# A change to a kernel

A Trainium2 kernel in Tile for eight cores. Each change is traced through the code before it is run; then its result is given, and at the end why.

## The inputs

From the reference program:

~~~python
kernel_name = 'mk_flamingo_gated_d1_seqx_r4_28e059'
~~~

The reference program's inputs, by name, type and shape, before any split over the cores:

~~~text
x: bfloat16 [16, 256, 512]
ctx_2048: bfloat16 [16, 256, 512]
g_xattn: bfloat16 [1]
g_ffn: bfloat16 [1]
L0_xattn_time_decay: bfloat16 [512]
L0_xattn_time_first: bfloat16 [512]
L0_ffn_router: bfloat16 [512, 8]
L0_ffn_w_up_gate: bfloat16 [8, 512, 704]
L0_ffn_w_down: bfloat16 [8, 352, 512]
L0_ffn_shared_w_up_gate: bfloat16 [512, 2816]
L0_ffn_shared_w_down: bfloat16 [1408, 512]
~~~

## The kernel

This version passes the check below.

~~~python
from concourse import bass, mybir
from concourse.masks import make_identity
from concourse.libnrt import TRN2_NUM_CORES_PER_NODE, PhysicalAddress, get_dma_mask_from_physical, logical_to_physical_core_id
AF = mybir.ActivationFunctionType
ALU = mybir.AluOpType
AX = mybir.AxisListType
F32 = mybir.dt.float32
BF = mybir.dt.bfloat16
U32 = mybir.dt.uint32
I32 = mybir.dt.int32
P = 128
D = 512
T = 256
E = 8
I = 352
J = 1408
CAP = 1280.0
SHIFT = 20.0
W = 130
NT = 15
NS = 12
NODE = TRN2_NUM_CORES_PER_NODE
def routes(node_id_4):
    phys = [logical_to_physical_core_id(lg, node_id_4, trn_type="TRN2") for lg in range(NODE)]
    return {phys[lg]: (lg % 8, phys[lg - lg % 8]) for lg in range(NODE)}
def input_shard_spec():
    c = ("core_a", "core_b", "hbm")
    return {"x": (c, None, None), "ctx_2048": (c, None, None)}
def kernel(tc, ins, outs):
    nc = tc.nc
    out = outs[0]
    pid = nc.partition_id()
    groups = [list(range(8))]
    with (
        tc.sbuf_pool(name="const", bufs=1) as cp,
        tc.sbuf_pool(name="wts", bufs=1) as wp,
        tc.sbuf_pool(name="wk", bufs=1) as sp,
        tc.sbuf_pool(name="wk2", bufs=2) as sp2,
        tc.sbuf_pool(name="wk4", bufs=3) as sp4,
        tc.psum_pool(name="ps", bufs=2) as pp,
    ):
        ep_cm = tc.sbuf_pool(name='early', bufs=1)
        ep = ep_cm.__enter__()
        x_sb = ep.tile([P, 4, D], BF, name="x_sb")
        v_sb = ep.tile([P, 4, D], BF, name="v_sb")
        td = cp.tile([P, 4], BF, name="td")
        tf = cp.tile([P, 4], BF, name="tf")
        gg = cp.tile([P, 2], BF, name="gg")
        rt = cp.tile([P, 4, E], BF, name="rt")
        for h in range(2):
            nc.sync.dma_start(out=x_sb[:, h, :], in_=ins["x"][0, h * P:(h + 1) * P, :])
        nc.sync.dma_start(out=td[:], in_=ins["L0_xattn_time_decay"][:].rearrange("(c p) -> p c", p=P))
        nc.sync.dma_start(out=tf[:], in_=ins["L0_xattn_time_first"][:].rearrange("(c p) -> p c", p=P))
        nc.sync.dma_start(out=x_sb[:, 2:4, :], in_=ins["x"][1].rearrange("(h p) d -> p h d", p=P))
        for b in range(2):
            nc.sync.dma_start(out=v_sb[:, 2 * b:2 * b + 2, :], in_=ins["ctx_2048"][b].rearrange("(h p) d -> p h d", p=P))
        nc.sync.dma_start(out=gg[:, 0:1], in_=ins["g_xattn"][:].unsqueeze(0).broadcast_to([P, 1]))
        nc.sync.dma_start(out=gg[:, 1:2], in_=ins["g_ffn"][:].unsqueeze(0).broadcast_to([P, 1]))
        nc.sync.dma_start(out=rt[:], in_=ins["L0_ffn_router"].rearrange("(c p) e -> p c e", p=P))
        wsu = wp.tile([P, 4, 2 * J], BF, name="wsu")
        for c in range(4):
            nc.sync.dma_start(out=wsu[:, c, :], in_=ins["L0_ffn_shared_w_up_gate"][c * P:(c + 1) * P, :])
        wsd = wp.tile([P, 11, D], BF, name="wsd")
        WU = 4 * 2 * I
        weu = wp.tile([P, E * WU], BF, name="weu")
        wed = wp.tile([P, E * 3 * D], BF, name="wed")
        xnd = nc.dram_tensor("xnd", [4 * P, D], BF)
        obuf = nc.dram_tensor("obuf", [NT * P, D], BF)
        loads = []
        for e in range(E):
            w3 = e * 3 * D
            for dst, src in ((weu[:, e * WU:(e + 1) * WU].rearrange("p (c m) -> p c m", c=4),
                              ins["L0_ffn_w_up_gate"][e].rearrange("(c p) m -> p c m", p=P)),
                             (wed[:, w3:w3 + 2 * D].rearrange("p (c d) -> p c d", c=2),
                              ins["L0_ffn_w_down"][e, 0:256, :].rearrange("(c p) d -> p c d", p=P)),
                             (wed[0:96, w3 + 2 * D:w3 + 3 * D], ins["L0_ffn_w_down"][e, 256:352, :])):
                loads.append(nc.sync.dma_start(out=dst, in_=src).ins)
        loads.append(nc.sync.dma_start(out=wsd[:], in_=ins["L0_ffn_shared_w_down"].rearrange("(c p) d -> p c d", p=P)).ins)
        nc.scalar.preload_act_table_set("natural_log_exp_and_others")
        nosync = mybir.DependencyInfo(mybir.DependencyClass.NoSync, mybir.DependencyReason.DATA)
        tp_cm = tc.sbuf_pool(name='tmp', bufs=2)
        tp = tp_cm.__enter__()
        zz = cp.tile([P, D], BF, name="zz")
        nc.vector.memset(zz[:], 0.0)
        idf = cp.tile([P, P], F32, name="idf")
        make_identity(nc, idf[:])
        idb = cp.tile([P, P], BF, name="idb")
        make_identity(nc, idb[:])
        epst = cp.tile([P, 1], F32, name="epst")
        nc.gpsimd.memset(epst[:], 1e-5)
        mh = cp.tile([P, 4], F32, name="mh")
        nc.gpsimd.memset(mh[:], -0.5)
        EEs = [tp.tile([P, 2, 2, 4, W], BF, name="EE") for b in range(2)]
        for EE in EEs:
            nc.gpsimd.memset(EE[:, :, :, :, 0:1], 0.0)
        ew = cp.tile([P, 4], F32, name="ew")
        nc.scalar.activation(ew[:], td[:], AF.Exp)
        nc.scalar.activation(ew[:], ew[:], AF.Exp, scale=-1.0)
        uab = cp.tile([P, 2, 4], F32, name="uab")
        nc.gpsimd.tensor_scalar(uab[:, 0, :], tf[:], -1.0, 0.0, op0=ALU.mult, op1=ALU.min)
        nc.gpsimd.tensor_scalar(uab[:, 1, :], tf[:], 0.0, None, op0=ALU.min)
        AB = cp.tile([P, 2, 4], F32, name="AB")
        ab_exp = nc.scalar.activation(AB[:], uab[:], AF.Exp)
        EW = ep.tile([P, 2, 4, W], F32, name="EW")
        for h in range(2):
            nc.gpsimd.tensor_copy(EW[:, h], ew[:].unsqueeze(2).broadcast_to([P, 4, W]))
            nc.gpsimd.memset(EW[:, h, :, 0:3 - h], 0.0)
        dg = ep.tile([P, 2, 4, P], BF, name="dg")
        for c in range(4):
            for j in range(2):
                nc.gpsimd.tensor_scalar(dg[:, j, c, :], idb[:], AB[:, j, c:c + 1], None, op0=ALU.mult)
        ltri = cp.tile([P, 8, 8], F32, name="ltri")
        nc.gpsimd.memset(ltri[:], 1.0)
        nc.gpsimd.affine_select(out=ltri[:], in_=ltri[:], pattern=[[1, 8], [-1, 8]], compare_op=ALU.is_gt,
                                fill=0.0, base=0, channel_multiplier=0)
        tri = cp.tile([P, P], BF, name="tri")
        nc.gpsimd.memset(tri[:], 1.0)
        nc.gpsimd.affine_select(out=tri[:], in_=tri[:], pattern=[[1, P]], compare_op=ALU.is_gt,
                                fill=0.0, base=0, channel_multiplier=-1)
        ones = cp.tile([P, P], BF, name="ones")
        nc.gpsimd.memset(ones[:], 1.0)
        iota8 = cp.tile([P, 8], F32, name="iota8")
        nc.gpsimd.iota(iota8[:], pattern=[[1, 8]], base=0, channel_multiplier=0, allow_small_or_imprecise_dtypes=True)
        iota16 = cp.tile([P, 16], F32, name="iota16")
        nc.gpsimd.iota(iota16[:], pattern=[[1, 16]], base=0, channel_multiplier=0, allow_small_or_imprecise_dtypes=True)
        iotap = cp.tile([P, 1], F32, name="iotap")
        nc.gpsimd.iota(iotap[:], pattern=[[0, 1]], base=0, channel_multiplier=1, allow_small_or_imprecise_dtypes=True)
        thr = cp.tile([P, 8, 4], F32, name="thr")
        nc.gpsimd.iota(thr[:], pattern=[[0, 8], [128, 4]], base=0, channel_multiplier=0, allow_small_or_imprecise_dtypes=True)
        ttc = cp.tile([P, 4, 2, 16], F32, name="ttc")
        nc.gpsimd.iota(ttc[:], pattern=[[1, 4], [0, 2], [0, 16]], base=0, channel_multiplier=0, allow_small_or_imprecise_dtypes=True)
        io1 = cp.tile([P, P], F32, name="io1")
        nc.gpsimd.iota(io1[:], pattern=[[1, P]], base=0, channel_multiplier=0, allow_small_or_imprecise_dtypes=True)
        iota128 = cp.tile([P, P], BF, name="iota128")
        nc.gpsimd.tensor_copy(iota128[:], io1[:])
        NX = 4
        Xb = [cp.tile([P, D], BF, name="Xb%d" % i) for i in range(NX)]
        for X in Xb:
            nc.gpsimd.memset(X[:], 0.0)
        x2 = sp.tile([P, 4, D], F32, name="x2")
        xnr = sp.tile([P, 4, D], BF, name="xnr")
        xnT = sp.tile([P, 4, 512], BF, name="xnT")
        lg = sp.tile([P, 4, E], F32, name="lg")
        hT = sp.tile([P, 11, 512], BF, name="hT")
        tg = cp.tile([P, 2], F32, name="tg")
        sync = mybir.DependencyInfo(mybir.DependencyClass.Sync, mybir.DependencyReason.DATA)
        def load_after(i, inst):
            tc.add_manual_dep(loads[i], inst.name, sync, reason="weights needed later")
        chain, pchain, achain = [], [], []
        def ordered(ch):
            def add(bi):
                if ch:
                    tc.add_manual_dep(bi.ins, ch[-1].name, nosync, reason="order of the WKV steps")
                ch.append(bi.ins)
                return bi
            return add
        dve, pool, act = ordered(chain), ordered(pchain), ordered(achain)
        achain.append(ab_exp.ins)
        last_exp = []
        warm = pp.tile([P, D], F32, name="warm", tag="pd")
        def keep_warm(n, after=None):
            for i in range(n):
                m = nc.tensor.matmul(warm[:], lhsT=zz[:, 0:P], rhs=zz[:], start=True, stop=True)
                if after is not None:
                    tc.add_manual_dep(m.ins, after.name, nosync, reason="between the WKV steps")
        mvs, rss, ks, vTs, vts, kTs, kms = [], [], [], [], [], {}, []
        for b in range(2):
            mvs.append(cp.tile([P, 2, 2], F32, name="mva%d" % b))
            rss.append(cp.tile([P, 2], F32, name="rsa%d" % b))
            ks.append(ks[0] if b else ep.tile([P, 2, D], F32, name="k_sb"))
            kms.append(cp.tile([P, 4], F32, name="km%d" % b))
            vTs.append(tp.tile([P, 4, T], BF, name="vs"))
        def ln_bn(b, h):
            st = sp2.tile([P, 6], F32, name="sta")
            dve(nc.vector.bn_stats(st[:], x_sb[:, 2 * b + h, :]))
            nc.vector.bn_aggr(mvs[b][:, h, :], st[:])
        def ln_rs(b):
            act(nc.scalar.activation(rss[b][:], mvs[b][:, :, 1], AF.Ln, bias=epst[:]))
            act(nc.scalar.activation(rss[b][:], rss[b][:], AF.Exp, scale=-0.5))
        def ln_k(b, h):
            dve(nc.vector.tensor_scalar(ks[b][:, h, :], x_sb[:, 2 * b + h, :], mvs[b][:, h, 0:1], rss[b][:, h:h + 1],
                                        op0=ALU.subtract, op1=ALU.mult))
        def ln_k_act(b, h):
            nm = sp2.tile([P, 1], F32, name="nma")
            dve(nc.vector.scalar_tensor_tensor(nm[:], mvs[b][:, h, 0:1], -1.0, rss[b][:, h:h + 1], op0=ALU.mult, op1=ALU.mult))
            act(nc.scalar.activation(ks[b][:, h, :], x_sb[:, 2 * b + h, :], AF.Identity, bias=nm[:], scale=rss[b][:, h:h + 1]))
        def v_t(b):
            vT = pp.tile([P, 4, T], BF, name="vT", tag="pa")
            for c in range(4):
                for h in range(2):
                    t = nc.tensor.transpose(vT[:, c, h * P:(h + 1) * P], v_sb[:, 2 * b + h, c * P:(c + 1) * P], idb[:])
            vts.append(vT)
            return t.ins
        def v_copy(b):
            act(nc.scalar.copy(vTs[b][:], vts[b][:]))
        def k_t(b):
            for cc in range(2):
                kTs[b, cc] = pp.tile([P, 2, 2, P], F32, name="kT", tag="pb" if b == 0 else "pc")
            for cc in range(2):
                for h in range(2):
                    for c2 in range(2):
                        c = 2 * cc + c2
                        t = nc.tensor.transpose(kTs[b, cc][:, c2, h, :], ks[b][:, h, c * P:(c + 1) * P], idf[:])
            return t.ins
        def k_max(b, cc):
            sl = slice(2 * cc, 2 * cc + 2)
            dve(nc.vector.tensor_reduce(kms[b][:, sl], kTs[b, cc][:].rearrange("p c h t -> p c (h t)"), axis=AX.X, op=ALU.max))
            dve(nc.vector.tensor_scalar(kms[b][:, sl], kms[b][:, sl], -1.0, SHIFT, op0=ALU.mult, op1=ALU.add))
        def k_exp(b, cc):
            for c2 in range(2):
                c = 2 * cc + c2
                last_exp.append(act(nc.scalar.activation(EEs[b][:, :, 0, c, 2:W], kTs[b, cc][:, c2], AF.Exp, bias=kms[b][:, c:c + 1])).ins)
        def wkv_ev(b, h):
            (dve if (b, h) == (0, 0) else pool)((nc.vector if (b, h) == (0, 0) else nc.gpsimd).tensor_mul(EEs[b][:, h, 1, :, 2:W], EEs[b][:, h, 0, :, 2:W], vTs[b][:, :, h * P:(h + 1) * P]))
        Ss, nds, xs, rs_ = {}, {}, {}, {}
        first_nd, up_mm = {}, []
        def wkv_scan(tt, a):
            b, h = tt // 2, tt % 2
            EE = EEs[b]
            src = EE[:, 0, a, :, 2:3] if h == 0 else Ss[tt - 1][:, a, :, W - 1:W]
            dve(nc.vector.tensor_copy(EE[:, h, a, :, 1:2], src))
            if a == 0:
                Ss[tt] = tp.tile([P, 2, 4, W], BF, name="S")
            S = Ss[tt]
            dve(nc.vector.tensor_tensor_scan(S[:, a].rearrange("p c t -> p (c t)"), EW[:, h].rearrange("p c t -> p (c t)"),
                                             EE[:, h, a].rearrange("p c t -> p (c t)"), 0.0, op0=ALU.mult, op1=ALU.add))
            ps = nds[tt, a] = pp.tile([P, D], F32, name="nd%d" % a, tag="pb")
            for c in range(4):
                m = nc.tensor.matmul(ps[:, c * P:(c + 1) * P], lhsT=S[:, a, c, 1:W - 1], rhs=dg[:, 0, c, :], start=True, stop=False)
                if c == 0:
                    first_nd[tt, a] = m.ins
                t = nc.tensor.matmul(ps[:, c * P:(c + 1) * P], lhsT=EE[:, h, a, c, 2:W], rhs=dg[:, 1, c, :], start=False, stop=True)
            if a == 0:
                r = rs_[tt] = tp.tile([P, D], F32, name="r")
                act(nc.scalar.activation(r[:], ps[:], AF.Ln))
                last_exp.append(act(nc.scalar.activation(r[:], r[:], AF.Exp, scale=-1.0)).ins)
            return t.ins
        def wkv_y(tt):
            r = rs_[tt]
            y = tp.tile([P, D], F32, name="y")
            dve(nc.vector.scalar_tensor_tensor(y[:], nds[tt, 1][:], tg[:, 0:1], r[:], op0=ALU.mult, op1=ALU.mult))
            if tt in (0, 3):
                dve(nc.vector.tensor_add(x2[:, tt, :], y[:], x_sb[:, tt, :]))
            else:
                pool(nc.gpsimd.tensor_add(x2[:, tt, :], y[:], x_sb[:, tt, :]))
        def wkv_bn(tt):
            mv = sp.tile([P, 1, 2], F32, name="mvb%d" % tt)
            st = sp2.tile([P, 6], F32, name="stb")
            dve(nc.vector.bn_stats(st[:], x2[:, tt, :]))
            dve(nc.vector.bn_aggr(mv[:, 0, :], st[:]))
            rs = sp.tile([P, 1], F32, name="rsb%d" % tt)
            dve(nc.vector.tensor_scalar_add(rs[:], mv[:, 0, 1:2], 1e-5))
            pool(nc.gpsimd.tensor_tensor(rs[:], rs[:], mh[:, 0:1], op=ALU.pow))
            xs[tt] = (mv, rs)
        def wkv_fin(tt):
            mv, rs = xs[tt]
            if tt in (0, 1, 3):
                xn = dve(nc.vector.tensor_scalar(xnr[:, tt, :], x2[:, tt, :], mv[:, 0, 0:1], rs[:], op0=ALU.subtract, op1=ALU.mult))
                if tt == 3:
                    load_after(3 * 5, xn.ins)
            else:
                nm = sp2.tile([P, 1], F32, name="nmb")
                dve(nc.vector.scalar_tensor_tensor(nm[:], mv[:, 0, 0:1], -1.0, rs[:], op0=ALU.mult, op1=ALU.mult))
                act(nc.scalar.activation(xnr[:, tt, :], x2[:, tt, :], AF.Identity, bias=nm[:], scale=rs[:]))
            nc.gpsimd.dma_start(out=xnd[tt * P:(tt + 1) * P, :], in_=xnr[:, tt, :])
            xT = pp.tile([P, 4, P], BF, name="xT", tag="pa")
            for c in range(4):
                nc.tensor.transpose(xT[:, c, :], xnr[:, tt, c * P:(c + 1) * P], idb[:])
            nc.scalar.copy(xnT[:, :, tt * P:(tt + 1) * P], xT[:])
            lp = pp.tile([P, E], F32, name="lp", tag="pa")
            for c in range(4):
                nc.tensor.matmul(lp[:], lhsT=xnT[:, c, tt * P:(tt + 1) * P], rhs=rt[:, c, :], start=(c == 0), stop=(c == 3))
            nc.vector.tensor_copy(lg[:, tt, :], lp[:])
        def shared_up(tt, groups=((0, 4), (4, 4), (8, 3))):
            for j0, n in groups:
                gp = pp.tile([P, 4, P], F32, name="gp", tag="pc")
                up = pp.tile([P, 4, P], F32, name="up", tag="pd")
                for dst, off in ((gp, 0), (up, J)):
                    for j in range(n):
                        for c in range(4):
                            m = nc.tensor.matmul(dst[:, j, :], lhsT=wsu[:, c, off + (j0 + j) * P:off + (j0 + j + 1) * P],
                                             rhs=xnT[:, c, tt * P:(tt + 1) * P], start=(c == 0), stop=(c == 3))
                            up_mm.append(m.ins)
                late = tt == 0 or (tt == 1 and j0 < 8)
                if late:
                    gc = sp.tile([P, 4, P], BF, name="gc%d_%d" % (tt, j0))
                    nc.scalar.copy(gc[:, 0:n, :], gp[:, 0:n, :])
                    gp = gc
                sg = sp2.tile([P, 4, P], BF, name="sg")
                si = nc.scalar.activation(sg[:, 0:n, :], gp[:, 0:n, :], AF.Silu)
                for le in last_exp[-1:]:
                    tc.add_manual_dep(si.ins, le.name, mybir.DependencyInfo(mybir.DependencyClass.NoSync, mybir.DependencyReason.DATA),
                                  reason="one activation table switch")
                hs = hT[:, j0:j0 + n, tt * P:(tt + 1) * P]
                if tt < 2:
                    nc.scalar.copy(hs, up[:, 0:n, :])
                    nc.gpsimd.tensor_mul(hs, sg[:, 0:n, :], hs)
                else:
                    m = nc.vector.tensor_mul(hs, sg[:, 0:n, :], up[:, 0:n, :])
                    tc.add_manual_dep(m.ins, xi_done[0].name, nosync, reason="the routed tiles wait for the slots")
        tail = ordered([])
        def shared_down(tt, dst):
            dp = pp.tile([P, D], F32, name="dp", tag="pb")
            for j in range(11):
                nc.tensor.matmul(dp[:], lhsT=hT[:, j, tt * P:(tt + 1) * P], rhs=wsd[:, j, :], start=(j == 0), stop=(j == 10))
            if dst is not None:
                tail(nc.vector.scalar_tensor_tensor(dst, dp[:], tg[:, 1:2], x2[:, tt, :], op0=ALU.mult, op1=ALU.add))
            return dp
        keep_warm(10)
        ln_bn(0, 0)
        ln_bn(0, 1)
        ln_rs(0)
        ln_k_act(0, 1)
        ln_k(0, 0)
        k_t(0)
        t = v_t(0)
        keep_warm(6, t)
        ln_bn(1, 0)
        ln_bn(1, 1)
        v_copy(0)
        ln_rs(1)
        for cc in range(2):
            k_max(0, cc)
            k_exp(0, cc)
        ln_k_act(1, 0)
        ln_k_act(1, 1)
        t = wkv_scan(0, 0)
        k_t(1)
        v_t(1)
        keep_warm(2, t)
        tq = cp.tile([P, 2], F32, name="tq")
        dve(nc.vector.tensor_scalar(tq[:], gg[:], 15.0, -15.0, op0=ALU.min, op1=ALU.max))
        act(nc.scalar.activation(tq[:], tq[:], AF.Exp, scale=2.0))
        v_copy(1)
        wkv_ev(0, 0)
        t = wkv_scan(0, 1)
        keep_warm(15, t)
        dve(nc.vector.tensor_scalar_add(tq[:], tq[:], 1.0))
        k_max(1, 0)
        k_exp(1, 0)
        dve(nc.vector.reciprocal(tq[:], tq[:]))
        dve(nc.vector.tensor_scalar(tg[:], tq[:], -2.0, 1.0, op0=ALU.mult, op1=ALU.add))
        wkv_ev(0, 1)
        wkv_y(0)
        wkv_bn(0)
        k_max(1, 1)
        k_exp(1, 1)
        wkv_fin(0)
        wkv_scan(1, 0)
        wkv_scan(1, 1)
        wkv_ev(1, 0)
        wkv_scan(2, 0)
        wkv_y(1)
        wkv_scan(2, 1)
        wkv_ev(1, 1)
        wkv_bn(1)
        wkv_scan(3, 0)
        wkv_fin(1)
        wkv_y(2)
        wkv_scan(3, 1)
        wkv_bn(2)
        wkv_y(3)
        wkv_fin(2)
        wkv_bn(3)
        wkv_fin(3)
        tp_cm.__exit__(None, None, None)
        ep_cm.__exit__(None, None, None)
        xi_done = []
        rp_cm = tc.sbuf_pool(name='rcv', bufs=1)
        rp = rp_cm.__enter__()
        m8 = sp.tile([P, 4, 8], F32, name="m8")
        i8 = sp.tile([P, 4, 8], U32, name="i8")
        TX = sp.tile([P, 4, 2, 3, 8], BF, name="TX")
        A = TX[:, :, :, 2, :]
        As = sp.tile([P, 4, 8], BF, name="As")
        C = sp.tile([P, 4, 8], F32, name="C")
        pr = sp.tile([P, 4, 2, 8], F32, name="pr")
        rk = sp.tile([P, 4, 2], F32, name="rk")
        P1 = sp.tile([P, 4, 2, P], BF, name="P1")
        cnt = sp.tile([P, 8], F32, name="cnt")
        ix = pp.tile([P, 3, 8], F32, name="ix", tag="pb")
        for t0, t1 in ((0, 2), (2, 4)):
            n = t1 - t0
            g = slice(t0, t1)
            for tt in range(t0, t1):
                nc.vector.max(m8[:, tt, :], lg[:, tt, :])
                nc.vector.max_index(i8[:, tt, :], m8[:, tt, :], lg[:, tt, :])
            nc.vector.tensor_tensor(A[:, g], iota8[:].unsqueeze(1).unsqueeze(1).broadcast_to([P, n, 2, 8]),
                                    i8[:, g, 0:2].unsqueeze(3).broadcast_to([P, n, 2, 8]), op=ALU.is_equal)
            nc.vector.tensor_add(As[:, g], A[:, g, 0, :], A[:, g, 1, :])
            cps = pp.tile([P, 3, 8], F32, name="cps", tag="pa")
            for i, tt in enumerate(range(t0, t1)):
                for t2 in range(tt):
                    nc.tensor.matmul(cps[:, i, :], lhsT=ones[:], rhs=As[:, t2, :], start=(t2 == 0), stop=False)
                nc.tensor.matmul(cps[:, i, :], lhsT=tri[:], rhs=As[:, tt, :], start=(tt == 0), stop=True)
            if t1 == 4:
                for tt in range(4):
                    nc.tensor.matmul(cps[:, 2, :], lhsT=ones[:], rhs=As[:, tt, :], start=(tt == 0), stop=(tt == 3))
            nc.vector.tensor_scalar(TX[:, g, :, 0, :], A[:, g], iotap[:], None, op0=ALU.mult)
            nc.vector.tensor_tensor(TX[:, g, :, 1, :], A[:, g], ttc[:, g, :, 0:8], op=ALU.mult)
            nc.vector.tensor_mul(pr[:, g], A[:, g], cps[:, 0:n, :].unsqueeze(2).broadcast_to([P, n, 2, 8]))
            nc.vector.tensor_reduce(rk[:, g], pr[:, g], axis=AX.X, op=ALU.add)
            for tt in range(t0, t1):
                for k in range(2):
                    nc.vector.tensor_scalar(P1[:, tt, k, :], iota128[:], rk[:, tt, k:k + 1], None, op0=ALU.is_equal)
                    nc.tensor.matmul(ix[:], lhsT=P1[:, tt, k, :], rhs=TX[:, tt, k], start=(tt + k == 0), stop=(tt + k == 4))
            nc.vector.tensor_copy(C[:, g], cps[:, 0:n, :])
            if t1 == 4:
                nc.vector.tensor_copy(cnt[:], cps[:, 2, :])
        def slot_tokens(ix, n, name):
            xa = sp.tile([P, 8], F32, name="xa" + name)
            xb = sp.tile([P, 8], F32, name="xb" + name)
            xl = sp.tile([P, 8], F32, name="xl" + name)
            xi = sp.tile([P, 8], I32, name="xi" + name)
            nc.vector.tensor_copy(xl[:, 0:n], ix[:, 0])
            nc.vector.scalar_tensor_tensor(xa[:, 0:n], ix[:, 1], 128.0, xl[:, 0:n], op0=ALU.mult, op1=ALU.add)
            nc.vector.tensor_scalar(xb[:, 0:n], ix[:, 2], -65536.0, 65536.0, op0=ALU.mult, op1=ALU.add)
            return nc.vector.tensor_add(xi[:, 0:n], xa[:, 0:n], xb[:, 0:n]), xi
        last, xi_a = slot_tokens(ix, 8, "a")
        xi_done.append(last.ins)
        g4 = sp.tile([P, 8, 3], F32, name="g4")
        nt = sp.tile([P, 8], F32, name="nt")
        nc.vector.tensor_tensor(g4[:], cnt[:].unsqueeze(2).broadcast_to([P, 8, 3]), thr[:, :, 1:4], op=ALU.is_gt)
        nc.vector.tensor_reduce(nt[:], g4[:], axis=AX.X, op=ALU.add)
        tm = sp.tile([P, 8, 8], F32, name="tm")
        nc.vector.tensor_mul(tm[:], ltri[:], nt[:].unsqueeze(1).broadcast_to([P, 8, 8]))
        tb = sp.tile([P, 8], F32, name="tb")
        nc.vector.tensor_reduce(tb[:], tm[:], axis=AX.X, op=ALU.add)
        nc.vector.tensor_scalar_add(tb[:], tb[:], 8.0)
        te = sp.tile([P, 8], F32, name="te")
        nc.vector.tensor_add(te[:], tb[:], nt[:])
        ge = sp.tile([P, 16, 8], F32, name="ge")
        nc.vector.tensor_tensor(ge[:], te[:].unsqueeze(1).broadcast_to([P, 16, 8]),
                                iota16[:].unsqueeze(2).broadcast_to([P, 16, 8]), op=ALU.is_le)
        et = sp.tile([P, 16], F32, name="et")
        nc.vector.tensor_reduce(et[:], ge[:], axis=AX.X, op=ALU.add)
        eti = sp.tile([P, 16], I32, name="eti")
        nc.vector.tensor_single_scalar(eti[:, 0:15], et[:, 0:15], 7.0, op=ALU.min)
        nc.vector.tensor_copy(eti[:, 15:16], te[:, 7:8])
        gj = sp.tile([P, 4, 2, 3], F32, name="gj")
        jj = sp.tile([P, 4, 2], F32, name="jj")
        rp_ = sp.tile([P, 4, 2], F32, name="rp_")
        nc.vector.tensor_tensor(gj[:], rk[:].unsqueeze(3).broadcast_to([P, 4, 2, 3]),
                                thr[:, :, 1:4].rearrange("p (a b) c -> p a b c", b=2), op=ALU.is_ge)
        nc.vector.tensor_reduce(jj[:], gj[:], axis=AX.X, op=ALU.add)
        nc.vector.scalar_tensor_tensor(rp_[:], jj[:], -128.0, rk[:], op0=ALU.mult, op1=ALU.add)
        tx = sp.tile([P, 8], F32, name="tx")
        nc.vector.scalar_tensor_tensor(tx[:], tb[:], -1.0, iota8[:], op0=ALU.add, op1=ALU.subtract)
        tl = sp.tile([P, 4, 2], F32, name="tl")
        nc.vector.tensor_mul(pr[:], A, tx[:].unsqueeze(1).unsqueeze(1).broadcast_to([P, 4, 2, 8]))
        nc.vector.tensor_reduce(tl[:], pr[:], axis=AX.X, op=ALU.add)
        nc.vector.tensor_mul(tl[:], tl[:], gj[:, :, :, 0])
        nc.vector.tensor_add(tl[:], tl[:], jj[:])
        nc.vector.tensor_tensor(tl[:], tl[:], i8[:, :, 0:2], op=ALU.add)
        slo = sp.tile([P, 4, 2], I32, name="slo")
        nc.vector.scalar_tensor_tensor(slo[:], tl[:], 128.0, rp_[:], op0=ALU.mult, op1=ALU.add)
        T1 = sp.tile([P, 4, 2, 3, 7], BF, name="T1")
        nc.vector.tensor_tensor(T1[:, :, :, 2, :], iota16[:, 8:15].unsqueeze(1).unsqueeze(1).broadcast_to([P, 4, 2, 7]),
                                tl[:].unsqueeze(3).broadcast_to([P, 4, 2, 7]), op=ALU.is_equal)
        nc.vector.tensor_scalar(T1[:, :, :, 0, :], T1[:, :, :, 2, :], iotap[:], None, op0=ALU.mult)
        nc.vector.tensor_tensor(T1[:, :, :, 1, :], T1[:, :, :, 2, :], ttc[:, :, :, 0:7], op=ALU.mult)
        P2 = rp.tile([P, 4, 2, P], BF, name="P2")
        def extra_slots():
            ix2 = pp.tile([P, 3, 7], F32, name="ix2", tag="pa")
            for tt in range(4):
                for k in range(2):
                    nc.vector.tensor_scalar(P2[:, tt, k, :], iota128[:], rp_[:, tt, k:k + 1], None, op0=ALU.is_equal)
                    nc.tensor.matmul(ix2[:], lhsT=P2[:, tt, k, :], rhs=T1[:, tt, k], start=(tt + k == 0), stop=(tt + k == 4))
            return slot_tokens(ix2, 7, "b")[1]
        def rows(t):
            xi = xi_a[:, t:t + 1] if t < 8 else xi_b[0][:, t - 8:t - 7]
            X = Xb[t % NX]
            g = nc.gpsimd.indirect_dma_start(out=X[:], out_offset=None, in_=xnd[:, :],
                                             in_offset=bass.IndirectOffsetOnAxis(xi, 0),
                                             bounds_check=4 * P - 1, oob_is_err=False)
            if t in (2, 4, 5):
                load_after(3 * {2: 6, 4: 7, 5: 8}[t], g.ins)
        def stage_x(t, st):
            if t < NS:
                rows(t)
            st["e"] = t if t < 8 else nc.tensor.value_load(eti[0:1, t:t + 1], min_val=0, max_val=7)
            X = Xb[t % NX]
            xp = pp.tile([P, 4, P], BF, name="xp", tag="pa")
            for c in range(4):
                nc.tensor.transpose(xp[:, c, :], X[:, c * P:(c + 1) * P], idb[:])
            st["XT"] = XT = sp4.tile([P, 4, P], BF, name="XT")
            nc.vector.tensor_copy(XT[:], xp[:])
        def cols(e, size, off, n):
            return slice(e * size + off, e * size + off + n) if isinstance(e, int) else bass.ds(e * size + off, n)
        def stage_gu(st):
            e, XT = st["e"], st["XT"]
            gp = pp.tile([P, I], F32, name="gp", tag="pc")
            up = pp.tile([P, I], F32, name="up", tag="pd")
            for dst, off in ((gp, 0), (up, I)):
                for c in range(4):
                    nc.tensor.matmul(dst[:], lhsT=XT[:, c, :], rhs=weu[:, cols(e, WU, c * 2 * I + off, I)], start=(c == 0), stop=(c == 3))
            sg = sp4.tile([P, I], BF, name="sgr")
            nc.scalar.activation(sg[:], gp[:], AF.Silu)
            st["hE"] = hE = sp4.tile([P, I], BF, name="hE")
            nc.vector.tensor_mul(hE[:], sg[:], up[:])
        def stage_t(st):
            hE = st["hE"]
            hp = pp.tile([P, 3, P], BF, name="hp", tag="pa")
            for j in range(3):
                n = 128 if j < 2 else 96
                nc.tensor.transpose(hp[:n, j, :], hE[:, j * P:j * P + n], idb[:])
            st["hX"] = hX = sp4.tile([P, 3, P], BF, name="hX")
            nc.vector.tensor_copy(hX[:, 0:2], hp[:, 0:2])
            nc.vector.tensor_copy(hX[:96, 2], hp[:96, 2])
        def stage_d(t, st):
            e, hX = st["e"], st["hX"]
            dp = pp.tile([P, D], F32, name="dp", tag="pb")
            for j in range(3):
                n = 128 if j < 2 else 96
                nc.tensor.matmul(dp[:], lhsT=hX[:n, j, :], rhs=wed[:n, cols(e, 3 * D, j * D, D)], start=(j == 0), stop=(j == 2))
            O = sp4.tile([P, D], BF, name="O")
            nc.scalar.copy(O[:], dp[:])
            nc.sync.dma_start(out=obuf[t * P:(t + 1) * P, :], in_=O[:])
        def steps(t0, t1, i, st):
            if t0 <= i < t1:
                st[i] = {}
                stage_x(i, st[i])
            if t0 <= i - 1 < t1:
                stage_gu(st[i - 1])
            if t0 <= i - 2 < t1:
                stage_t(st[i - 2])
            if t0 <= i - 3 < t1:
                stage_d(i - 3, st[i - 3])
        def routed(t0, t1):
            st = {}
            for i in range(t0, t1 + 3):
                steps(t0, t1, i, st)
        def capacity():
            allc = sp.tile([P, 8, 8], F32, name="allc")
            with tc.collective(replica_groups=groups, shared_outs=[allc[:]], sems=1) as cc:
                (recv,) = cc.sems
                inc = cc.remote_dma_broadcast_einops(allc[:], cnt[:], remote_sem=recv, repeat="R p f -> S p R f")
                cc.wait_inc(recv, inc, acquire=[allc[:]])
            gm = sp.tile([P, 8, 8], F32, name="gm")
            nc.vector.tensor_mul(gm[:], allc[:].rearrange("p r e -> p e r"),
                                 ltri[:, bass.ds(pid, 1), :].broadcast_to([P, 8, 8]))
            G = sp.tile([P, 8], F32, name="G")
            nc.vector.tensor_reduce(G[:], gm[:], axis=AX.X, op=ALU.add)
            val = sp.tile([P, 4, 8], F32, name="val")
            nc.vector.tensor_add(val[:], C[:], G[:].unsqueeze(1).broadcast_to([P, 4, 8]))
            nc.vector.tensor_single_scalar(val[:], val[:], CAP, op=ALU.is_lt)
            w = sp.tile([P, 4, 2], F32, name="w")
            dl = sp.tile([P, 4], F32, name="dl")
            nc.vector.tensor_sub(dl[:], m8[:, :, 0], m8[:, :, 1])
            nc.scalar.activation(dl[:], dl[:], AF.Tanh, scale=0.5)
            nc.vector.tensor_scalar(w[:, :, 0], dl[:], 0.5, 0.5, op0=ALU.mult, op1=ALU.add)
            nc.vector.tensor_scalar(w[:, :, 1], dl[:], -0.5, 0.5, op0=ALU.mult, op1=ALU.add)
            vk = sp.tile([P, 4, 2], F32, name="vk")
            nc.vector.tensor_mul(pr[:], A[:], val[:].unsqueeze(2).broadcast_to([P, 4, 2, 8]))
            nc.vector.tensor_reduce(vk[:], pr[:], axis=AX.X, op=ALU.add)
            nc.vector.tensor_mul(w[:], w[:], vk[:])
            nc.vector.tensor_scalar(w[:], w[:], tg[:, 1:2], None, op0=ALU.mult)
            return w
        xi_b = []
        st = {}
        shared_up(0)
        for (tt, a), k in {(1, 0): 3, (1, 1): 14, (2, 0): 26, (2, 1): 47, (3, 0): 68}.items():
            tc.add_manual_dep(first_nd[tt, a], up_mm[k].name, nosync, reason="the scan takes that long")
        shared_up(1)
        shared_up(2, ((0, 4), (4, 4)))
        for i in range(NS):
            if i == 1:
                shared_up(2, ((8, 3),))
            if i == 3:
                xi_b.append(extra_slots())
                w = capacity()
            if i == 11:
                shared_down(0, x2[:, 0, :])
            steps(0, NS, i, st)
        ntot = nc.values_load(eti[0:1, 15:16], min_val=0, max_val=NT)
        ov = out.rearrange("(r b) (h p) d -> p r (b h) d", r=8, p=P)
        every = [rp.tile([P, 8, D], BF, name="every%d" % tt) for tt in range(4)]
        same = routes(0) == routes(1)
        with tc.collective(replica_groups=groups, shared_outs=[t[:] for t in every], sems=4) as cc:
            O2 = {}
            def choices(tt, tiles):
                for k in range(2):
                    O2[tt, k] = rp.tile([P, D], BF, name="O%d_%d" % (tt, k))
                    nc.gpsimd.indirect_dma_start(out=O2[tt, k][:], out_offset=None, in_=obuf[0:tiles * P, :],
                                                 in_offset=bass.IndirectOffsetOnAxis(slo[:, tt, k:k + 1], 0),
                                                 bounds_check=tiles * P - 1, oob_is_err=False)
            def combine(tt):
                tail(nc.vector.scalar_tensor_tensor(x2[:, tt, :], O2[tt, 0][:], w[:, tt, 0:1], x2[:, tt, :], op0=ALU.mult, op1=ALU.add))
                dst = O2[tt, 1][:] if tt == 0 else x2[:, tt, :]
                tail(nc.vector.scalar_tensor_tensor(dst, O2[tt, 1][:], w[:, tt, 1:2], x2[:, tt, :], op0=ALU.mult, op1=ALU.add))
                if tt:
                    dp = shared_down(tt, None)
                    tail(nc.vector.scalar_tensor_tensor(O2[tt, 1][:], dp[:], tg[:, 1:2], x2[:, tt, :], op0=ALU.mult, op1=ALU.add))
            def send(tt):
                for arm in tc.SwitchCoreId([mybir.EngineType.Pool], n=NODE if same else 4 * NODE):
                    me = arm.pa.phys
                    rank, root = routes(arm.node_id_4 & 1)[me]
                    pa = PhysicalAddress.from_phys(root)
                    mask = get_dma_mask_from_physical(me, root)
                    cc.remote_dma(every[tt][:, rank, :], O2[tt, 1][:], remote_sem=cc.sems[tt], pid=pa.pnc,
                                  routing_id=pa.rid, dma_engine_mask=mask)
                    if rank == 0:
                        phys = {r: p for p, (r, q) in routes(arm.node_id_4 & 1).items() if q == root}
                        n = sum(bin(get_dma_mask_from_physical(phys[r], root)).count("1") for r in range(8))
                        cc.wait_inc(cc.sems[tt], n, acquire=[every[tt][:]])
                        if tt == 0:
                            nc.gpsimd.dma_start(out=ov[:, :, tt, :], in_=every[tt][:])
            choices(0, 8)
            combine(0)
            for t in range(NS, NT):
                rows(t)
            send(0)
            for i in range(12, NS + 3):
                steps(0, NS, i, st)
            with tc.If(ntot > NS):
                routed(NS, NS + 1)
                with tc.If(ntot > NS + 1):
                    routed(NS + 1, NT)
            for tt in range(1, 4):
                choices(tt, NT)
            combine(1)
            combine(2)
            shared_up(3)
            combine(3)
            for tt in range(1, 4):
                send(tt)
            with tc.If(pid < 1):
                for tt in range(1, 4):
                    nc.sync.dma_start(out=ov[:, :, tt, :], in_=every[tt][:])
        rp_cm.__exit__(None, None, None)
~~~

## The check

Each version is built for the chip and then run in the instruction-level simulator with its race detector on. The run must end, and the outputs must be finite and agree with the reference within bounds. A version can fail by a data race, a semaphore race, a deadlock, NaN or inf, wrong values, a read of memory that it has not written, or a refusal by the build. The simulator fills memory that was never written with NaN and refuses most reads of bytes that still belong to an earlier tile. Tile gives a tile its slot at its first write; tiles of one tag take their slots in the order in which the code first writes them, while other ready work may be reordered; a deadlock over slots is found when the kernel is built.

## Change 1, to the kernel above

~~~diff
--- before.py
+++ after.py
@@ -271,6 +271,7 @@
             for c in range(4):
                 nc.tensor.matmul(lp[:], lhsT=xnT[:, c, tt * P:(tt + 1) * P], rhs=rt[:, c, :], start=(c == 0), stop=(c == 3))
             nc.vector.tensor_copy(lg[:, tt, :], lp[:])
+        tail = ordered([])
         def shared_up(tt, groups=((0, 4), (4, 4), (8, 3))):
             for j0, n in groups:
                 gp = pp.tile([P, 4, P], F32, name="gp", tag="pc")
@@ -297,12 +298,13 @@
                     nc.gpsimd.tensor_mul(hs, sg[:, 0:n, :], hs)
                 else:
                     m = nc.vector.tensor_mul(hs, sg[:, 0:n, :], up[:, 0:n, :])
+                    if tt == 3:
+                        tail(m)
                     tc.add_manual_dep(m.ins, xi_done[0].name, nosync, reason="the routed tiles wait for the slots")
-        tail = ordered([])
-        def shared_down(tt, dst):
+        def shared_down(tt, dst, cols=slice(0, D)):
             dp = pp.tile([P, D], F32, name="dp", tag="pb")
             for j in range(11):
-                nc.tensor.matmul(dp[:], lhsT=hT[:, j, tt * P:(tt + 1) * P], rhs=wsd[:, j, :], start=(j == 0), stop=(j == 10))
+                nc.tensor.matmul(dp[:, cols], lhsT=hT[:, j, tt * P:(tt + 1) * P], rhs=wsd[:, j, cols], start=(j == 0), stop=(j == 10))
             if dst is not None:
                 tail(nc.vector.scalar_tensor_tensor(dst, dp[:], tg[:, 1:2], x2[:, tt, :], op0=ALU.mult, op1=ALU.add))
             return dp
@@ -574,9 +576,11 @@
             steps(0, NS, i, st)
         ntot = nc.values_load(eti[0:1, 15:16], min_val=0, max_val=NT)
         ov = out.rearrange("(r b) (h p) d -> p r (b h) d", r=8, p=P)
-        every = [rp.tile([P, 8, D], BF, name="every%d" % tt) for tt in range(4)]
+        H = D // 2
+        units = [(tt, slice(0, D)) for tt in range(3)] + [(3, slice(0, H)), (3, slice(H, D))]
+        every = [rp.tile([P, 8, cs.stop - cs.start], BF, name="every%d" % u) for u, (tt, cs) in enumerate(units)]
         same = routes(0) == routes(1)
-        with tc.collective(replica_groups=groups, shared_outs=[t[:] for t in every], sems=4) as cc:
+        with tc.collective(replica_groups=groups, shared_outs=[t[:] for t in every], sems=len(units)) as cc:
             O2 = {}
             def choices(tt, tiles):
                 for k in range(2):
@@ -584,29 +588,33 @@
                     nc.gpsimd.indirect_dma_start(out=O2[tt, k][:], out_offset=None, in_=obuf[0:tiles * P, :],
                                                  in_offset=bass.IndirectOffsetOnAxis(slo[:, tt, k:k + 1], 0),
                                                  bounds_check=tiles * P - 1, oob_is_err=False)
-            def combine(tt):
+            def base(tt):
                 tail(nc.vector.scalar_tensor_tensor(x2[:, tt, :], O2[tt, 0][:], w[:, tt, 0:1], x2[:, tt, :], op0=ALU.mult, op1=ALU.add))
-                dst = O2[tt, 1][:] if tt == 0 else x2[:, tt, :]
+                dst = O2[0, 1][:] if tt == 0 else x2[:, tt, :]
                 tail(nc.vector.scalar_tensor_tensor(dst, O2[tt, 1][:], w[:, tt, 1:2], x2[:, tt, :], op0=ALU.mult, op1=ALU.add))
-                if tt:
-                    dp = shared_down(tt, None)
-                    tail(nc.vector.scalar_tensor_tensor(O2[tt, 1][:], dp[:], tg[:, 1:2], x2[:, tt, :], op0=ALU.mult, op1=ALU.add))
-            def send(tt):
+            def final(u):
+                tt, cs = units[u]
+                dp = shared_down(tt, None, cs)
+                tail(nc.vector.scalar_tensor_tensor(O2[tt, 1][:, cs], dp[:, cs], tg[:, 1:2], x2[:, tt, cs], op0=ALU.mult, op1=ALU.add))
+            def store(eng, u):
+                tt, cs = units[u]
+                eng.dma_start(out=ov[:, :, tt, cs], in_=every[u][:])
+            def send(u):
                 for arm in tc.SwitchCoreId([mybir.EngineType.Pool], n=NODE if same else 4 * NODE):
                     me = arm.pa.phys
                     rank, root = routes(arm.node_id_4 & 1)[me]
                     pa = PhysicalAddress.from_phys(root)
                     mask = get_dma_mask_from_physical(me, root)
-                    cc.remote_dma(every[tt][:, rank, :], O2[tt, 1][:], remote_sem=cc.sems[tt], pid=pa.pnc,
+                    cc.remote_dma(every[u][:, rank, :], O2[units[u][0], 1][:, units[u][1]], remote_sem=cc.sems[u], pid=pa.pnc,
                                   routing_id=pa.rid, dma_engine_mask=mask)
                     if rank == 0:
                         phys = {r: p for p, (r, q) in routes(arm.node_id_4 & 1).items() if q == root}
                         n = sum(bin(get_dma_mask_from_physical(phys[r], root)).count("1") for r in range(8))
-                        cc.wait_inc(cc.sems[tt], n, acquire=[every[tt][:]])
-                        if tt == 0:
-                            nc.gpsimd.dma_start(out=ov[:, :, tt, :], in_=every[tt][:])
+                        cc.wait_inc(cc.sems[u], n, acquire=[every[u][:]])
+                        if u == 0:
+                            store(nc.gpsimd, 0)
             choices(0, 8)
-            combine(0)
+            base(0)
             for t in range(NS, NT):
                 rows(t)
             send(0)
@@ -618,13 +626,17 @@
                     routed(NS + 1, NT)
             for tt in range(1, 4):
                 choices(tt, NT)
-            combine(1)
-            combine(2)
+            base(1)
+            final(1)
+            base(2)
+            final(2)
             shared_up(3)
-            combine(3)
-            for tt in range(1, 4):
-                send(tt)
+            base(3)
+            for u in range(3, 5):
+                final(u)
+            for u in range(1, 5):
+                send(u)
             with tc.If(pid < 1):
-                for tt in range(1, 4):
-                    nc.sync.dma_start(out=ov[:, :, tt, :], in_=every[tt][:])
+                for u in range(1, 5):
+                    store(nc.sync, u)
         rp_cm.__exit__(None, None, None)
~~~

### Trace

1. Hunks in order.
 - `tail = ordered([])` moves above `shared_up`.
 - `shared_up`: for `tt == 3` the VectorE `m` joins the `tail` chain (tags pc, pd, sg involved).
 - `shared_down` gains `cols`; it writes `dp[:, cols]` from `wsd[:, j, cols]` (tag pb).
 - `units` has five entries; `every` becomes five tiles, widths 512, 512, 512, 256, 256; the collective has `sems=len(units)`, that is 5.
 - `combine` splits into `base(tt)` and `final(u)`; `store(eng, u)` is new; `send` takes a unit and indexes `every[u]`, `O2[tt, 1][:, cs]`, `cc.sems[u]`.
 - The ending becomes base/final 1, base/final 2, `shared_up(3)`, base 3, final 3 and 4, sends 1 to 4, stores 1 to 4.

2. Names. Is `tail` bound when `shared_up` first runs? Its definition now precedes both functions, and the first call comes far later. `cols` in `shared_down` hides the outer function `cols`, which the body of `shared_down` never calls; `stage_gu` and `stage_d` still see the function, since the parameter is local. `H` is new and 256; `h` in the earlier helpers is another name. `cs` and `tt` in the list comprehensions do not leak. This closes.

3. The chain. Links in code order: `shared_down(0, ...)` at i = 11, base(0) two, base(1) two, final(1), base(2) two, final(2), three `m` of `shared_up(3)`, base(3) two, final(3), final(4). All are `nc.vector`, so a NoSync edge on that one queue asks for no semaphore. Each edge points backwards in code, since `ordered` takes `ch[-1]`, so no cycle comes from the chain alone. The second manual dependency of `m`, on `xi_done[0]`, points at an instruction from before the routed tiles, so it is also backwards.

4. Can the chain form a cycle with slots? Group (0,4) and group (4,4) of tt = 3 take the two slots of pc and of pd; group (8,3) must wait until the `m` of the first group releases its `up`. That `m` follows final(2), which needs the dp of unit 2 in tag pb, O2[2,0] and O2[2,1], and base(2). The dp order in pb is: the routed dp tiles, with the dp of `shared_down(0, ...)` among them at i = 11, dp of unit 1, dp of unit 2, dp of unit 3, dp of unit 4. Unit 2 needs only the release of the tile two before it, a routed dp, freed by `nc.scalar.copy(O[:], dp[:])`. Its matmuls read hT for tt = 2, written much earlier. None of this needs the third group of `shared_up(3)`. If the first two groups run early on TensorE, their results sit in pc and pd, while pb remains a separate tag. The sg slots, two in sp2, are likewise freed by the same `m`, and nothing before final(2) in the chain needs sg: the last earlier users are in `shared_up(2)`, whose `m` is not in the chain. Then base(3), final(3), final(4): dp of unit 3 takes the slot of unit 1, read by final(1), earlier in the chain; dp of unit 4 takes the slot of unit 2, read by final(2). No cycle.

5. PSUM of the halves. final(3) calls `shared_down(3, None, slice(0, 256))`: 11 matmuls into dp columns 0 to 255, 256 fp32 or 1024 bytes of one 2 KiB bank. `start=(j == 0)` clears bits of the whole bank, the zero region the Trainium skill describes. Does final(4) then clear the bits of the other half during accumulation? It allocates its own dp, another slot and another bank. Within each, j = 0 overwrites and j = 1 to 10 add. Does anything read unwritten columns? `dp[:, cs]` reads exactly the columns written; the full `dp[:]` read occurs only with `dst` given, and that call leaves `cols` at 0 to 512. Closed.

6. Arithmetic of tt = 3. base(3) writes x2 with w0 times O2[3,0], then writes x2 again with w1 times O2[3,1] added. final(3) writes O2[3,1][:, 0:256] as dp times tg plus x2[:, 3, 0:256]; final(4) the same for 256 to 511. Does final overwrite O2[3,1] before base read it? The base reads come earlier in the chain, and Tile tracks the tile's write after read. For tt = 1 and 2, cs is 0 to 512, so final equals the old lines. For tt = 0, base writes O2[0,1] directly, and x2[:, 0] already holds the shared part from i = 11. Each operand is one PSUM tensor plus one SBUF tensor, with `tg[:, 1:2]` a pointer scalar; that is legal for VectorE, whose limit of one PSUM tensor input the Trainium skill states.

7. Transfers. send(3) on rank 5: source O2[3,1][:, 0:256], [128, 256] bf16, destination every[3][:, 5, :], [128, 256]. send(4) goes to every[4][:, 5, :]. Shapes match, and units 0, 1, 2 stay [128, 512]. Dim 0 of both sides remains 128 partitions, and the mask is chosen from `me` and `root` as before, so does the wait value still fit? `n` sums the bits of the eight masks; the increment count follows engines, not columns. Each unit has its own semaphore, 0 to 4, so increments of unit 3 cannot fill the wait of unit 4. A shared semaphore would be the hazard, and `remote_sem=cc.sems[u]` avoids it.

8. Order between cores. All cores run sends 1, 2, 3, 4 on Pool in the same order; only rank 0 waits, after issuing its own transfer. No other core waits for a transfer from rank 0 within these sends, so rank 0's wait for unit 1 cannot hold back a peer.

9. Stores. `ov[:, :, 3, 0:256]` is [128, 8, 256], matching every[3]; `ov[:, :, 3, 256:512]` matches every[4]. The two stores write disjoint columns and together cover row block 3. Each reads after `wait_inc(..., acquire=[every[u][:]])` for its own u. Unit 0 is stored from Pool in `send(0)` under `u == 0`; units 1 to 4 from sync under `pid < 1`. No unit is missed or stored twice.

10. Space. every was 4 × 8192 = 32768 bytes per partition; it is now 3 × 8192 + 2 × 4096 = 32768. SBUF and PSUM do not grow. One semaphore more is asked for; of the 256 on the core some are reserved. How `tc.collective` allocates them is not printed.

11. Weighing. The riskiest new access is the pair of half-width sends from O2[3,1] into separate tiles; `every[u]`, `cc.sems[u]` and matching `cs` on both ends close it. The next is the `m` edges in `tail`, closed by code order with pb apart from pc and pd. No fault was found, so the forecast is that the version passes.

Verdict before the run: it passes the check (chance of passing: 87 in 100).

### Result

The version passed the check.

## Why change 1 passed

A near version deadlocked:

~~~text
concourse.bass_interp.DeadlockException: Deadlock detected!
Tile dp_2316 (needed by I-2278, BassTileConditionalBlock from kernel.py::616) is waiting for a slot of tag 'pb' of pool 'ps' (bufs=2); only 1 of that tag's slots is held (by dp_2266), but this control-flow block can't start until as many are free as its body uses.
If the tiles on a line above must be live at the same time, raise bufs= for their tag or give some of them another tag.
Core 0, ins I-2415, InstDMACopy from kernel.py::584 deadlocked waiting for instruction I-2411, InstDMACopy from kernel.py::518 to complete in instruction I-2415
[cut]
~~~

From that version to this one (the hunks that bear on the fault; 4 others are left out):

~~~diff
--- before.py
+++ after.py
@@ -585,12 +589,16 @@
                                                  in_offset=bass.IndirectOffsetOnAxis(slo[:, tt, k:k + 1], 0),
                                                  bounds_check=tiles * P - 1, oob_is_err=False)
-            def combine(tt, dp=None):
+            def base(tt):
                 tail(nc.vector.scalar_tensor_tensor(x2[:, tt, :], O2[tt, 0][:], w[:, tt, 0:1], x2[:, tt, :], op0=ALU.mult, op1=ALU.add))
-                dst = O2[tt, 1][:] if tt == 0 else x2[:, tt, :]
+                dst = O2[0, 1][:] if tt == 0 else x2[:, tt, :]
                 tail(nc.vector.scalar_tensor_tensor(dst, O2[tt, 1][:], w[:, tt, 1:2], x2[:, tt, :], op0=ALU.mult, op1=ALU.add))
-                if tt:
-                    dp = dp or shared_down(tt, None)
-                    tail(nc.vector.scalar_tensor_tensor(O2[tt, 1][:], dp[:], tg[:, 1:2], x2[:, tt, :], op0=ALU.mult, op1=ALU.add))
-            def send(tt):
+            def final(u):
+                tt, cs = units[u]
+                dp = shared_down(tt, None, cs)
+                tail(nc.vector.scalar_tensor_tensor(O2[tt, 1][:, cs], dp[:, cs], tg[:, 1:2], x2[:, tt, cs], op0=ALU.mult, op1=ALU.add))
+            def store(eng, u):
+                tt, cs = units[u]
+                eng.dma_start(out=ov[:, :, tt, cs], in_=every[u][:])
+            def send(u):
                 for arm in tc.SwitchCoreId([mybir.EngineType.Pool], n=NODE if same else 4 * NODE):
                     me = arm.pa.phys
@@ -613,5 +621,4 @@
             for i in range(12, NS + 3):
                 steps(0, NS, i, st)
-            d1 = shared_down(1, None)
             with tc.If(ntot > NS):
                 routed(NS, NS + 1)
@@ -620,12 +627,16 @@
             for tt in range(1, 4):
                 choices(tt, NT)
-            combine(1, d1)
-            combine(2)
+            base(1)
+            final(1)
+            base(2)
+            final(2)
             shared_up(3)
-            combine(3)
-            for tt in range(1, 4):
-                send(tt)
+            base(3)
+            for u in range(3, 5):
+                final(u)
+            for u in range(1, 5):
+                send(u)
             with tc.If(pid < 1):
-                for tt in range(1, 4):
-                    nc.sync.dma_start(out=ov[:, :, tt, :], in_=every[tt][:])
+                for u in range(1, 5):
+                    store(nc.sync, u)
         rp_cm.__exit__(None, None, None)
~~~

The weakest place is the life of a `dp` tile in tag `pb` around `with tc.If(ntot > NS):`. The pool has `bufs=2`, and `routed(NS + 1, NT)` alone runs `stage_d` for tiles 13 and 14, each allocating a `dp`. The rule comes from the message: a control-flow block cannot start until as many slots are free as its body uses.

The near version called `d1 = shared_down(1, None)` before that `If` and read it in `combine(1, d1)` after it. The message shows one slot held by `dp_2266` while the block waits for `pb`. That tile is `d1`: every other `dp` before the block is freed by an operation that does not wait for the block. The reader of `d1` comes late in `tail`: it adds x2 that was already combined with O2 from `choices(1, NT)`, which gathers `obuf` rows that tiles in the block may write. So block and `d1` wait on each other. The pair I-2415 and I-2411 likely is such a gather behind an `obuf` store.

Here `dp = shared_down(tt, None, cs)` stands inside `final(u)`, first called after the `If` and after `choices`. No `dp` is open across the block: those before it end in `nc.scalar.copy(O[:], dp[:])` or the `tail` op of unit 0. The kernel before the change was protected likewise, by allocating inside `combine` after the `If`.

On a chip. No chip run of this version is shown, and a pass in the simulator leaves that open.

The trace in hindsight. The forecast was right. Step 4 decided it: it listed the `pb` order with the routed `dp` tiles before unit 1, which is why no `dp` spans the block. It never tested the conditional block's own demand for slots, the place that broke nearby, so its closing covers only part of the risk.

Step 8 is false in "only rank 0 waits, after issuing its own transfer": `cc.wait_inc` by default executes nothing and holds no engine; the later stores of `every[u]` wait for the count. Its conclusion about peers survives.

Step 10 left the collective's allocation of semaphores open; the pass settles that five were granted. The byte sum of 32768 recounts correctly.

To carry over. When a matmul result is moved ahead of a Tile `If`, check whether its PSUM tile stays live across the block and whether its reader depends on that block; count the tag's free slots against those the body uses.
